# Second-residual add of the first token pair moved from the GpSimd stream to the Vector stream, in the steady loop and in the last block but one

A Trainium2 kernel in raw Bass, reviewed for correctness before it was run.

## The reference

~~~python
import numpy as np
import jax
import jax.numpy as jnp
def _softmax(x, axis=-1):
    return jax.nn.softmax(x, axis=axis)
def _gelu(x):
    return jax.nn.gelu(x, approximate=True)
def _silu(x):
    return jax.nn.silu(x)
def _sigmoid(x):
    return jax.nn.sigmoid(x)
def _layernorm(x, axis=-1, eps=1e-05):
    m = jnp.mean(x, axis=axis, keepdims=True)
    v = jnp.var(x, axis=axis, keepdims=True)
    return (x - m) / jnp.sqrt(v + eps)
def _scatter_add(tgt, idx, src, axis=0):
    return tgt.at[idx].add(src)
def _segment_sum(src, seg, n):
    return jax.ops.segment_sum(src, seg, n)
kernel_name = 'mk_seq_postln_d1_jaxref_r2_eff1e5'
def setup_inputs(seed: int=0):
    np.random.seed(seed)
    _w = jnp.asarray
    def _L0_attn_setup():
        import jax, jax.numpy as jnp
        import numpy as np
        import math
        NUM_RFS = 512
        DIM = 512
        OUT_DIM = 512
        B, S = (4, 1024)
        def _rfs(xw, ab, AB, gs):
            dot_products = jnp.einsum('...d,rd->...r', xw, ab[:, None] * gs)
            correction = (0.5 * jnp.sum(xw * xw, axis=-1))[..., None] * (ab * ab)
            return 1.0 / math.sqrt(NUM_RFS) * AB * jnp.exp(dot_products - correction)
        key = jax.random.key(seed)
        k1, k2, k3, k4 = jax.random.split(key, 4)
        x = jax.random.normal(k1, (B, S, DIM), dtype=jnp.float32) * 0.03
        input_weights = jax.random.normal(k2, (OUT_DIM, DIM), dtype=jnp.float32) * 0.03
        xis = jax.random.uniform(k3, (NUM_RFS,), dtype=jnp.float32) * 0.5
        proj_matrix = jax.random.normal(k4, (NUM_RFS, DIM), dtype=jnp.float32)
        return {'x': x, 'input_weights': input_weights, 'xis': xis, 'proj_matrix': proj_matrix}
    _L0_attn_in = _L0_attn_setup()
    def _L0_ffn_setup():
        import jax, jax.numpy as jnp
        import numpy as np
        INPUT_SIZE = 512
        OUTPUT_SIZE = 512
        key = jax.random.key(seed)
        kx, kt, kp, ktn, kpn = jax.random.split(key, 5)
        x = jax.random.normal(kx, (8, 1024, INPUT_SIZE), dtype=jnp.float32)
        theta = jax.random.normal(kt, (INPUT_SIZE, OUTPUT_SIZE), dtype=jnp.float32) * 0.02
        phi = jax.random.normal(kp, (INPUT_SIZE, OUTPUT_SIZE), dtype=jnp.float32) * 0.02
        theta_noise = jax.random.normal(ktn, (INPUT_SIZE, OUTPUT_SIZE), dtype=jnp.float32) * 0.01
        phi_noise = jax.random.normal(kpn, (INPUT_SIZE, OUTPUT_SIZE), dtype=jnp.float32) * 0.01
        return {'x': x, 'theta': theta, 'phi': phi, 'theta_noise': theta_noise, 'phi_noise': phi_noise}
    _L0_ffn_in = _L0_ffn_setup()
    _d = {'L0_attn_x': _L0_attn_in['x'], 'L0_attn_input_weights': _L0_attn_in['input_weights'], 'L0_attn_xis': _L0_attn_in['xis'], 'L0_attn_proj_matrix': _L0_attn_in['proj_matrix'], 'L0_ffn_theta': _L0_ffn_in['theta'], 'L0_ffn_phi': _L0_ffn_in['phi'], 'L0_ffn_theta_noise': _L0_ffn_in['theta_noise'], 'L0_ffn_phi_noise': _L0_ffn_in['phi_noise']}
    _x0 = _d['L0_attn_x']
    _d['L0_attn_x'] = jax.random.normal(jax.random.fold_in(jax.random.key(seed), 1), (4, 2048, 512), dtype=_x0.dtype)
    del _x0
    return _d
def reference(L0_attn_x, L0_attn_input_weights, L0_attn_xis, L0_attn_proj_matrix, L0_ffn_theta, L0_ffn_phi, L0_ffn_theta_noise, L0_ffn_phi_noise):
    def _L0_attn_ref(x, input_weights, xis, proj_matrix):
        import jax, jax.numpy as jnp
        import numpy as np
        import math
        NUM_RFS = 512
        DIM = 512
        OUT_DIM = 512
        B, S = (4, 1024)
        def _rfs(xw, ab, AB, gs):
            dot_products = jnp.einsum('...d,rd->...r', xw, ab[:, None] * gs)
            correction = (0.5 * jnp.sum(xw * xw, axis=-1))[..., None] * (ab * ab)
            return 1.0 / math.sqrt(NUM_RFS) * AB * jnp.exp(dot_products - correction)
        ab = xis
        AB = jnp.exp(xis)
        weights = _rfs(input_weights, ab, AB, proj_matrix)
        feats = _rfs(x, ab, AB, proj_matrix)
        return jnp.einsum('bsr,or->bso', feats, weights)
    def _L0_ffn_ref(x, theta, phi, theta_noise, phi_noise):
        import jax, jax.numpy as jnp
        import numpy as np
        INPUT_SIZE = 512
        OUTPUT_SIZE = 512
        real = jnp.einsum('bti,io->bto', x, jnp.cos(theta + theta_noise))
        imag = jnp.einsum('bti,io->bto', x, jnp.sin(phi + phi_noise))
        return jnp.sqrt(real * real + imag * imag)
    x = L0_attn_x
    x = _layernorm(x + _L0_attn_ref(x, L0_attn_input_weights, L0_attn_xis, L0_attn_proj_matrix), axis=-1)
    x = _layernorm(x + _L0_ffn_ref(x, L0_ffn_theta, L0_ffn_phi, L0_ffn_theta_noise, L0_ffn_phi_noise), axis=-1)
    return x
_drawn_inputs = setup_inputs
def setup_inputs(seed=0):
    import zlib
    import numpy as np
    out = dict(_drawn_inputs(seed))
    spreads = {}
    factors = {'L0_ffn_theta': 8.0, 'L0_ffn_theta_noise': 8.0}
    for name, (base, spread) in spreads.items():
        noise = np.random.default_rng([zlib.crc32(name.encode()), seed]).standard_normal(out[name].shape)
        drawn = base * np.exp(spread * noise) if base else spread * noise
        out[name] = jnp.asarray(drawn.astype(out[name].dtype))
    for name, factor in factors.items():
        out[name] = (out[name] * factor).astype(out[name].dtype)
    return out
~~~

## The kernel before

This version passed the check below.

Parts that the change does not touch are left out, as marked.

~~~python
from contextlib import ExitStack
import numpy as np
import concourse.bass as bass
from concourse import mybir
P = 128
ALU = mybir.AluOpType
ACT = mybir.ActivationFunctionType
F32 = mybir.dt.float32
F32R = mybir.dt.float32r
EPS = 1e-5
TWO_PI_A = 6.28125
TWO_PI_B = float(np.float32(2 * np.pi - TWO_PI_A))
ROUNDER = 1.5 * 2.0**23
PI_INSIDE = float(np.nextafter(np.float32(np.pi), np.float32(0)))
HALF_PI = float(np.float32(np.pi / 2))
def build(nc, xT, x, wT, xis, gsT, theta, phi, theta_noise, phi_noise, out):
    T, D = x.shape
    R = gsT.shape[1]
    O = wT.shape[1]
    B = 512
    NB = T // B
    C = D // P
    H = C // 2
    Q = H * P
# ... lines 25 to 29 left out
    turned_dram = [nc.dram_tensor(f"turned_pair_{p}", (2 * D, P), F32, kind="Internal").ap() for p in range(2)]
    norms_dram = [nc.dram_tensor(f"token_norms_{k}", (B,), F32, kind="Internal").ap() for k in range(2)]
    with ExitStack() as ctx:
        sb = lambda name, shape, dt=F32: ctx.enter_context(nc.sbuf_tensor(name, shape, dt))
        def sb_two_views(name, shape):
            with nc.sbuf_tensor(f"plain_{name}", shape, F32) as plain:
                pass
            return sb(name, shape, F32R), plain
        bank = lambda name: ctx.enter_context(nc.psum_tensor(name, [P, 512], F32))
        sem = lambda name: ctx.enter_context(nc.semaphore(name))
# ... lines 40 to 92 left out
        AB = sb("AB", [P, C])
# ... lines 94 to 146 left out
        U_copied, W_copied = sem("U_copied"), sem("W_copied")
        neg_mean2_made, shift2_made, damp_made = sem("neg_mean2_made"), sem("shift2_made"), sem("damp_made")
        chunk_sums_made, mean_done = sem("chunk_sums_made"), sem("mean_done")
        total_hi_made, total_lo_made = sem("total_hi_made"), sem("total_lo_made")
# ... lines 151 to 164 left out
        WARM_UP = 9
        TURN_CREDIT = 2
        SQUARE_CREDIT = 2 * C
        STORE_CREDIT = 16
        PHASE_ORDER = [(j, part) for js in (range(H), range(H, C)) for part in range(2) for j in js]
        PHASE_ORDER_FIRST = [(j, part) for part in range(2) for j in range(C)]
        PLAIN = 2
        PAIRED_ORDER = [(0, "M1"), (0, "M7"), (0, "M2"), (0, "M6"), (0, "M4"), (0, "M5"), (1, "M1"),
                        (0, "M3"), (1, "M7"), (1, "M6"), (1, "M2"), (1, "M5"), (1, "M4"), (1, "M3")]
        SPLIT_ORDER = [(0, "M1"), (0, "M7"), (0, "M2"), (0, "M6"), (0, "M4"), (0, "M5"), (0, "M3")]
        ALONE_ORDER = ["M1", "M7", "M6", "M2", "M5", "M4", "M3"]
        QUARTERS = len(ALONE_ORDER)
        JOIN_ORDER = ["V", "C11", "C22", "C21"]
        JOINS = len(JOIN_ORDER)
        HALF_SUMS = ["S1", "S2", "S3", "S4"]
        QUARTER_SUMS = ["T1", "T4", "T3", "T2"]
        SUMS_ORDER = ["T1", "T3", "T2", "T4"]
# ... lines 182 to 190 left out
        NORMS_ON_PE = 2
        norm_ps = [turn_ps[1], token_ps[0]]
        FIRST_EXPONENTS = [(0, 0), (0, 1), (0, 2), (1, 0), (0, 3), (1, 1), (1, 2), (1, 3)]
        first_phase_ps = [token_ps, turn_ps + project_ps]
        wide_project_ps = project_ps + turn_ps
        BANKS = [{"sum": four[0], "M7": four[1], "M2": four[2], "M4": four[3]} for four in (token_ps, wide_project_ps)]
# ... lines 197 to 296 left out
                sp.dma_start(out_tiles[NB - 1][i], o_tile[:, i, :]).then_inc(out_stored[i], 16)
            sp.wait_ge(last_out_made, 1)
            sp.dma_start(out_tiles[NB - 1][2], z[:, 0, :]).then_inc(last_stored, 16)
            sp.wait_ge(last_stored, 32)
            for k in range(2):
                sp.wait_ge(out_stored[k], STORE_CREDIT + 16 * (NB * C // 2 - 1))
        @block.gpsimd
        def _(pool):
            pool.memset(norm_col[:, :, :], 0.0).then_inc(columns_cleared, 1)
            pool.memset(neg_half[:, :], -0.5).then_inc(exponent_set, 1)
            pool.memset(eps[:, :], EPS).then_inc(exponent_set, 1)
            pool.memset(minus_one[:, :], -1.0).then_inc(exponent_set, 1)
            pool.memset(root_d[:, :], float(D)**0.5).then_inc(exponent_set, 1)
            pool.memset(ident[:, :], 0.0).then_inc(ident_made, 1)
            pool.wait_ge(ident_made, 1)
            pool.affine_select(out=ident[:, :], in_=ident[:, :], compare_op=ALU.not_equal, fill=1.0,
                               base=0, pattern=[[-1, P]], channel_multiplier=1).then_inc(ident_made, 1)
            for c in range(C):
                pool.wait_ge(wT_hi_made if c else wT_first_hi_made, max(c, 1))
                pool.tensor_tensor(turned(zT_lo, c), z[:, c, :], turned(zT_hi, c).bitcast(F32), ALU.subtract).then_inc(wT_lo_made, 1)
            def add_noise(buf, c, noise, loaded, n):
                pool.wait_ge(loaded[c], 16)
                pool.dma_start(buf[:, c, :], by_chunk(noise)[:, c, :], accum_op=ALU.add).then_inc(noise_added[n + c], 16)
            steps = 0
            def count_turns(angles, whole_turns, c, n, offset):
                nonlocal steps
                angle, turns = angles[:, c, :], whole_turns[:, c, :]
                pool.wait_ge(noise_added[n + c], 16)
                if offset:
                    pool.tensor_scalar(angle, angle, offset, 1.0, ALU.add, ALU.mult).then_inc(trig_step, 1)
                    steps += 1
                    pool.wait_ge(trig_step, steps)
                pool.tensor_scalar(turns, angle, 1.0 / (2 * np.pi), ROUNDER, ALU.mult, ALU.add).then_inc(trig_step, 1)
                steps += 1
                pool.wait_ge(trig_step, steps)
                if n:
                    pool.tensor_scalar(turns, turns, -ROUNDER, -TWO_PI_A, ALU.add, ALU.mult).then_inc(turns_made, 1)
                    return
                pool.tensor_scalar(turns, turns, -ROUNDER, -TWO_PI_A, ALU.add, ALU.mult).then_inc(trig_step, 1)
                steps += 1
                pool.wait_ge(trig_step, steps)
                pool.tensor_tensor(angle, angle, turns, ALU.add).then_inc(turns_made, 1)
            for c in range(C):
                add_noise(theta_angle, c, theta_noise, theta_loaded, 0)
            for c in range(C - 1):
                count_turns(theta_angle, theta_turns, c, 0, HALF_PI)
            for c in range(C):
                add_noise(phi_angle, c, phi_noise, phi_loaded, C)
            def root2(b, j):
                n = C * b + j + 1
                pool.wait_ge(mv2_made, n)
                pool.wait_ge(damp_made, 2 * (b + 1))
                pool.tensor_tensor(var_eps2[:, j:j + 1], mv2[:, j, 1:2], damp[:, j:j + 1], ALU.add).then_inc(var2_made, 1)
                pool.wait_ge(var2_made, n)
                pool.tensor_tensor(rstd2[:, j:j + 1], var_eps2[:, j:j + 1], neg_half[:, 0:1], ALU.pow).then_inc(rstd2_made, 1)
            def make_damp(b, var_made):
                pool.wait_ge(var_made, C * (b - 1) if var_made is mv_made else C * (b + 1))
                pool.tensor_tensor(damp[:, :], mv[:, :, 1], eps[:, :], ALU.add).then_inc(damp_made, 1)
                pool.wait_ge(damp_made, 2 * b + 1)
                pool.tensor_tensor(damp[:, :], damp[:, :], eps[:, :], ALU.mult).then_inc(damp_made, 1)
            def sum_chunks(k, raw):
                pool.wait_ge(sine_made, 4 * C)
                pool.tensor_tensor(chunk_sums[k], raw[:, 0:H, :], raw[:, H:C, :], ALU.add).then_inc(chunk_sums_made, 1)
                pool.wait_ge(chunk_sums_made, 2 * k + 1)
                pool.tensor_tensor(chunk_sums[k][:, 0, :], chunk_sums[k][:, 0, :], chunk_sums[k][:, 1, :],
                                   ALU.add).then_inc(chunk_sums_made, 1)
            def pair_sum(b, p):
                pool.wait_ge(square_done, 2 * C * b + C * p + C + SQUARE_CREDIT)
                pool.tensor_tensor(parts[:, p, :, 0, :], parts[:, p, :, 0, :], parts[:, p, :, 1, :], ALU.add).then_inc(sum_made, 2)
            def pair_residual2(b, p):
                pool.wait_ge(mag_made, C * b + 2 * p + 2)
                pool.tensor_tensor(parts[:, p, :, 0, :], z[:, 2 * p:2 * p + 2, :], parts[:, p, :, 0, :], ALU.add).then_inc(y2_made, 2)
            def pair_scale2(b, p):
                n = C * b + 2 * p + 2
                both = slice(2 * p, 2 * p + 2)
                pool.wait_ge(mv2_made, n)
                pool.wait_ge(damp_made, 2 * b + 2)
                pool.tensor_tensor(var_eps2[:, both], mv2[:, both, 1], damp[:, both], ALU.add).then_inc(var2_made, 2)
                pool.tensor_tensor(neg_mean2[:, both], mv2[:, both, 0], minus_one[:, :], ALU.mult).then_inc(neg_mean2_made, 2)
                pool.wait_ge(var2_made, n)
                pool.tensor_tensor(rstd2[:, both], var_eps2[:, both], neg_half[:, :], ALU.pow).then_inc(rstd2_made, 2)
                pool.wait_ge(rstd2_made, n)
                pool.wait_ge(neg_mean2_made, n - C)
                pool.tensor_tensor(shift2[:, both], neg_mean2[:, both], rstd2[:, both], ALU.mult).then_inc(shift2_made, 2)
            pool.wait_ge(exponent_set, 4)
            count_turns(theta_angle, theta_turns, 3, 0, HALF_PI)
            pool.wait_ge(squares_made, 2 * C)
            pool.wait_ge(xT_lo_made, C)
            for c in range(C):
                count_turns(phi_angle, phi_turns, c, C, 0.0)
            make_damp(0, first_var_made)
            sum_chunks(0, theta_turns)
            sum_chunks(1, phi_turns)
            for j in range(C):
                root2(0, j)
            make_damp(1, first_var_made)
            def step(b, behind_plain=False):
                if not behind_plain:
                    pair_sum(b - 1, 1)
                pair_scale2(b - 1, 0)
                pair_scale2(b - 1, 1)
                make_damp(b, mv_made)
                pair_residual2(b, 0)
            step(PLAIN, behind_plain=True)
            with pool.Fori(PLAIN + 1, NB - 1) as b:
                step(b)
            b = NB - 1
            pair_scale2(b - 1, 0)
            pair_scale2(b - 1, 1)
            make_damp(b, mv_made)
            def residual_tile(n, j):
                pool.wait_ge(mag_made, C * b + n + 1)
                pool.tensor_tensor(parts[:, j // 2, j % 2, 0, :], last_z[:, j, :], parts[:, j // 2, j % 2, 0, :],
                                   ALU.add).then_inc(last_residual_made, 1)
            def scale_tile(n, j, mean_scale):
                one = slice(j, j + 1)
                pool.wait_ge(damp_made, 2 * b + 2)
                pool.tensor_tensor(var_eps2[:, one], mv2[:, j, 1:2], damp[:, one], ALU.add).then_inc(var2_made, 1)
                pool.tensor_tensor(neg_mean2[:, one], mv2[:, j, 0:1], mean_scale, ALU.mult).then_inc(neg_mean2_made, 1)
                pool.wait_ge(var2_made, C * b + n + 1)
                pool.tensor_tensor(rstd2[:, one], var_eps2[:, one], neg_half[:, 0:1], ALU.pow).then_inc(rstd2_made, 1)
                pool.wait_ge(rstd2_made, C * b + n + 1)
                pool.wait_ge(neg_mean2_made, C * (b - 1) + n + 1)
                pool.tensor_tensor(shift2[:, one], neg_mean2[:, one], rstd2[:, one], ALU.mult).then_inc(shift2_made, 1)
            residual_tile(0, 1)
            residual_tile(1, 0)
            for n, j in enumerate((1, 0, 3)):
                pool.wait_ge(mv2_made, C * b + n + 1)
                scale_tile(n, j, minus_one[:, 0:1])
        @block.scalar
        def _(act):
            act.sem_inc(square_done, SQUARE_CREDIT)
            for c in range(C):
                act.dma_start(z[:, c, :], by_chunk(wT)[:, c, :]).then_inc(wT_loaded[c], 16)
            def sum_square(q, j, slot, k):
                n = C * (q - NORMS_ON_PE) + j
                if not (isinstance(q, int) and n == 0):
                    act.wait_ge(sumsq_done, n)
                nc.scalar.activation(unused[:, :], x_tok[:, slot, j, :], ACT.Square,
                                     accum_out=norm_col[:, k, j:j + 1]).then_inc(sumsq_done, 1)
            def square_columns(q, c, src):
                nc.scalar.activation(squares[q][c], src[:, c, :], ACT.Square).then_inc(squares_made, 1)
            def copy_norms(q):
                act.wait_ge(norm_done, q + 1)
                nc.scalar.activation(norm_bc[:, q % 2, :], norm_ps[q][:, :], ACT.Copy).then_inc(norm_copied, 1)
            def round_total(n, made, count):
                act.wait_ge(made, count)
                nc.scalar.activation(total_hi[n], totals[n][:, 0, :], ACT.Copy).then_inc(total_hi_made, 1)
            def split_hi(b, raw):
                if b:
                    act.wait_ge(xT_loaded, 16 * b)
                for c in range(C):
                    if b == 0:
                        act.wait_ge(xT_first_loaded[c], 16)
                    if b == 0 and c == H:
                        round_total(0, squares_summed, 3)
                    nc.scalar.activation(xT_hi[:, c, :], raw[:, c, :], ACT.Copy).then_inc(xT_hi_made, 1)
            for c in range(C):
                act.wait_ge(gs_loaded[c], 16)
                nc.scalar.activation(gs_hi[:, c, :], gs_raw[:, c, :], ACT.Copy).then_inc(gs_hi_made, 1)
                act.wait_ge(wT_loaded[c], 16)
                if c:
                    nc.scalar.activation(turned(zT_hi, c), z[:, c, :], ACT.Copy).then_inc(wT_hi_made, 1)
                square_columns(0, c, z)
            act.wait_ge(xis_loaded, 16)
            nc.scalar.activation(AB[:, :], ab[:, :], ACT.Exp).then_inc(AB_made, 1)
            split_hi(0, xT_first)
            for c in range(C):
                square_columns(1, c, xT_first)
            copy_norms(0)
            def weights(j, n):
                k = n % 2
                act.wait_ge(expo_made, n + 1)
                nc.scalar.activation(W_raw[:, k, :], expo[:, k, :], ACT.Exp, scale=ab[:, j:j + 1]).then_inc(exp_done, 2)
                act.wait_ge(exp_done, 2 * (n + 1))
                act.wait_ge(W_scale_made, 1)
                nc.scalar.activation(W_hi[:, j, :], W_raw[:, k, :], ACT.Copy,
                                     scale=W_scale[:, j:j + 1]).then_inc(W_hi_made, 1)
            def features(n, j, k=None):
                exponents = F_raw[:, j, :] if k is None else expo[:, k, :]
                act.wait_ge(expo_made, n + 1)
                nc.scalar.activation(F_hi[:, j, :], exponents, ACT.Exp, scale=ab[:, j:j + 1]).then_inc(exp_done, 1)
                nc.scalar.activation(F_raw[:, j, :], exponents, ACT.Exp, scale=ab[:, j:j + 1]).then_inc(exp_done, 1)
            for n, (q, j) in enumerate(FIRST_EXPONENTS):
                if q == 0:
                    weights(j, n)
                else:
                    if j == 0:
                        copy_norms(1)
                    features(n, j, n % 2)
            act.wait_ge(project_done, 2 * C)
            act.wait_ge(columns_cleared, 1)
            act.wait_ge(x_loaded[1], 16)
            for j in range(C):
                sum_square(2, j, 1, 0)
            split_hi(1, xT_second)
            def sine(angles, raw, c, hi, n):
                act.wait_ge(angle_made, n + c + 1)
                nc.scalar.activation(hi, angles[:, c, :], ACT.Sin).then_inc(sine_made, 1)
                nc.scalar.activation(raw[:, c, :], angles[:, c, :], ACT.Sin).then_inc(sine_made, 1)
            def cosine(c):
                sine(theta_angle, theta_turns, c, cos_hi[:, c, :], 0)
            def round_columns(h):
                both = slice(H * h, H * h + H)
                nc.scalar.activation(xT_hi[:, both, :], xT_raw[:, both, :], ACT.Copy).then_inc(xT_hi_made, H)
# ... lines 502 to 578 left out
            def second_step():
# ... lines 580 to 586 left out
                def second_variance(j):
                    n = C * b + j
                    act.wait_ge(neg_mean1_made, n + 1)
                    act.wait_ge(first_var_made, n)
                    act.wait_ge(damp_made, 1)
                    nc.scalar.activation(o_tile[:, 1, :], z[:, j, :], ACT.Square, scale=float(D)**-0.5,
                                         bias=neg_mean1[:, j:j + 1], accum_out=mv[:, j, 1:2]).then_inc(first_var_made, 1)
# ... lines 594 to 779 left out
        def _(pe):
# ... lines 781 to 933 left out
            RIGHT = {"M1": quarter(cos_hi, cos_lo, 0), "M2": quarter(cos_hi, cos_lo, H), "M3": quarter(low_sin_hi, low_sin_lo, 0),
                     "M4": quarter_sum("T4"), "M5": quarter_sum("T1"), "M6": quarter_sum("T2"), "M7": quarter_sum("T3")}
            LEFT = {"M1": 0, "M2": 1, "M4": 2, "M5": 3, "M6": 4, "M7": 5, "M3": 6}
            OPENS = ["M1", "M7", "M2", "M4"]
# ... lines 938 to 1012 left out
        def _(dve):
# ... lines 1014 to 1138 left out
            def next_exponent(b, slot, j, banks=project_ps + project_ps):
                if j >= 2:
                    dve.wait_ge(exp_done, 2 * (C * (b + 2) + j - 1))
                exponent(C * (b + 2) + j, j, slot, banks[j], expo[:, j % 2, :])
            def pair_stats2(b, p, i):
                dve.wait_ge(y2_made, C * b + 2 * p + 2)
                nc.vector.bn_stats(stats2[:, 2 * p + i, :], parts[:, p, i, 0, :]).then_inc(stats2_made, 1)
# ... lines 1146 to 1210 left out
            def second_step():
# ... lines 1212 to 1253 left out
                first_moments2(0)
                first_moments2(1)
                split_features(C * (b + 2) + 3, 3)
                upper_cos, lower_cos, upper_sin, lower_sin = [plain_T_lo[:, H * k:H * k + H, :] for k in range(4)]
                T1, T4, T3, T2 = upper_cos, lower_cos, upper_sin, lower_sin
                tt(T1, upper_sin, upper_cos, ALU.subtract).then_inc(sums_made, 1)
                dve.wait_ge(sums_made, 1)
                tt(T3, lower_sin, upper_sin, ALU.subtract).then_inc(sums_made, 1)
                dve.wait_ge(first_var_made, 2 * C)
                first_norm2(0)
                first_norm2(1)
                dve.wait_ge(sums_made, 2)
                tt(T2, lower_sin, T1, ALU.subtract).then_inc(sums_made, 1)
                dve.wait_ge(sums_made, 3)
                tt(T4, lower_cos, T2, ALU.subtract).then_inc(sums_made, 1)
                first_stats2(2)
                first_stats2(3)
                first_moments2(2)
                first_moments2(3)
                def split_sums(name):
                    k = QUARTER_SUMS.index(name)
                    both = slice(H * k, H * k + H)
                    dve.wait_ge(sums_hi_made, SUMS_ORDER.index(name) + 1)
                    lower(T_lo[:, both, :], plain_T_lo[:, both, :], T_hi[:, both, :]).then_inc(T_made, 1)
                split_sums("T1")
                pair_sum(b, 0)
                split_sums("T3")
                turn_norms(b + 3, 0)
                first_norm2(2)
                first_norm2(3)
                split_sums("T2")
                pair_residual2(b, 0)
                split_sums("T4")
                pair_sum(b, 1)
                split_columns(b + 2, 0)
            def pair_sum(b, p):
                dve.wait_ge(square_done, 2 * C * b + C * p + C + SQUARE_CREDIT)
                tt(parts[:, p, :, 0, :], parts[:, p, :, 0, :], parts[:, p, :, 1, :], ALU.add).then_inc(sum_made, 2)
            def pair_residual2(b, p):
                dve.wait_ge(mag_made, C * b + 2 * p + 2)
                tt(parts[:, p, :, 0, :], z[:, 2 * p:2 * p + 2, :], parts[:, p, :, 0, :], ALU.add).then_inc(y2_made, 2)
            def turn_squares(b, p, src=z, squares=turned_squares):
                both = slice(2 * p, 2 * p + 2)
                dve.wait_ge(y_made, C * b + 2 * p + 2)
                nc.vector.transpose(squares[p], src[:, both, :]).then_inc(squares_turned, 1)
            def landed_half_sums(b, p, raws=pair_raw):
                n = 8 * (b - PLAIN) + 4 * p
                raw = raws[p]
                A11, A12, A21, A22 = [raw[:, k * Q:(k + 1) * Q] for k in (0, 1, 6, 2)]
                S1, S2, S3, S4 = [raw[:, (3 + k) * Q:(4 + k) * Q] for k in range(4)]
                dve.wait_ge(halves_landed[p], 48 * (b - PLAIN + 1))
                tt(S1, A22, A21, ALU.add).then_inc(half_sums_made, 1)
                tt(S3, A11, A21, ALU.subtract).then_inc(half_sums_made, 1)
                dve.wait_ge(half_sums_made, n + 1)
                tt(S2, S1, A11, ALU.subtract).then_inc(half_sums_made, 1)
                dve.wait_ge(half_sums_made, n + 3)
                tt(S4, A12, S2, ALU.subtract).then_inc(half_sums_made, 1)
            def split_halves(b, p, his=pair_hi, los=pair_lo, raws=pair_raw):
                dve.wait_ge(halves_hi_made, 2 * (b - PLAIN) + p + 1)
                dve.wait_ge(half_sums_made, 8 * (b - PLAIN) + 4 * p + 4)
                lower(los[p][:, 0:3 * Q], raws[p][:, 0:3 * Q], his[p][:, 0:3 * Q]).then_inc(halves_lo_made, 1)
            def split_half_sums(b, p, his=pair_hi, los=pair_lo, raws=pair_raw):
                dve.wait_ge(half_sums_hi_made, 2 * (b - PLAIN) + p + 1)
                lower(los[p][:, 3 * Q:7 * Q], raws[p][:, 3 * Q:7 * Q], his[p][:, 3 * Q:7 * Q]).then_inc(half_sums_lo_made, 1)
            def join_V(b, p, bank, place, **how):
                dve.wait_ge(U_copied, 2 * (b - PLAIN) + p + 1)
                dve.wait_ge(quarter_done, quarters_done(b, p, "M7", **how))
                tt(place[:, 1, 0, :], BANKS[bank]["M7"][:, :], place[:, 1, 0, :], ALU.add).then_inc(joined, 1)
            def join_C11(b, p, bank, place, **how):
                dve.wait_ge(first_copied, 2 * (b - PLAIN) + p + 1)
                dve.wait_ge(quarter_done, quarters_done(b, p, "M2", **how))
                tt(place[:, 0, 0, :], BANKS[bank]["M2"][:, :], place[:, 0, 0, :], ALU.add).then_inc(joined, 1)
            def join_C22(b, p, bank, place):
                dve.wait_ge(W_copied, 2 * (b - PLAIN) + p + 1)
                tt(place[:, 1, 1, :], BANKS[bank]["M7"][:, :], place[:, 1, 1, :], ALU.add).then_inc(joined, 1)
            def join_C21(b, p, bank, place, **how):
                dve.wait_ge(joined, joins_done(b, p, "V"))
                dve.wait_ge(quarter_done, quarters_done(b, p, "M4", **how))
                tt(place[:, 1, 0, :], BANKS[bank]["M4"][:, :], place[:, 1, 0, :], ALU.add).then_inc(joined, 1)
            def open_step(b, pair, slot, behind_plain=False):
                dve.wait_ge(x_loaded[slot], 16 * (pair + 1))
                if behind_plain:
                    dve.wait_ge(y2_made, C * (b - 1) + 2)
                    residual1(b, slot, 0)
                    pair_stats2(b - 1, 0, 0)
                    residual1(b, slot, 1)
                    turn_squares(b, 0)
                    split_columns(b + 1, 1)
                    pair_stats2(b - 1, 0, 1)
                    pair_stats2_made(b - 1, 0)
                    stats1(b, 0)
                    pair_moments2(0)
                    stats1_made(b, 0)
                    dve.wait_ge(damp_made, 2 * b - 1)
                    moments1(0)
                else:
                    pair_stats2(b - 1, 0, 1)
                    pair_stats2_made(b - 1, 0)
                    residual1(b, slot, 0)
                    pair_moments2(0)
                    stats1(b, 0)
                    stats1_made(b, 0)
                    residual1(b, slot, 1)
                    moments1(0)
                    turn_squares(b, 0)
                pair_residual2(b - 1, 1)
                pair_stats2(b - 1, 1, 0)
                residual1(b, slot, 2)
                pair_stats2(b - 1, 1, 1)
                pair_stats2_made(b - 1, 1)
                stats1(b, 1)
                pair_moments2(1)
                stats1_made(b, 1)
                residual1(b, slot, 3)
                moments1(1)
                turn_squares(b, 1)
                stats1(b, 2)
                stats1_made(b, 2)
                stats1(b, 3)
                moments1(2)
                stats1_made(b, 3)
                dve.wait_ge(norms_loaded, 16 * (b + 2 - NORMS_ON_PE + 1))
                next_exponent(b, slot, 0, wide_project_ps)
                moments1(3)
                next_exponent(b, slot, 1, wide_project_ps)
                landed_half_sums(b, 0)
                split_halves(b, 0)
                next_exponent(b, slot, 2, wide_project_ps)
                split_half_sums(b, 0)
                next_exponent(b, slot, 3, wide_project_ps)
            def step(b, pair, slot, behind_plain=False):
                first, second = parts[:, 0], parts[:, 1]
                open_step(b, pair, slot, behind_plain)
                landed_half_sums(b, 1)
                split_halves(b, 1)
                split_feature_pair(C * (b + 2) + 1, 0)
                split_feature_pair(C * (b + 2) + 3, 1)
                split_half_sums(b, 1)
                join_V(b, 0, 0, first)
                join_C11(b, 0, 0, first)
                join_C22(b, 0, 0, first)
                join_C21(b, 0, 0, first)
                join_V(b, 1, 1, second)
                pair_sum(b, 0)
                join_C11(b, 1, 1, second)
                turn_norms(b + 3, 1 - slot)
                join_C22(b, 1, 1, second)
                join_C21(b, 1, 1, second)
                split_columns(b + 2, 0)
                split_columns(b + 2, 1)
                pair_stats2(b, 0, 0)
            def last_steps():
                e, b = NB - 2, NB - 1
                first, second = parts[:, 0], parts[:, 1]
                open_step(e, NB // 2 - 1, 0)
                def sum_tile(p, i, squares):
                    dve.wait_ge(square_done, 2 * C * b + SQUARE_CREDIT + squares)
                    tile = halves_of(p, True)[:, i]
                    tt(tile[:, 0, :], tile[:, 0, :], tile[:, 1, :], ALU.add).then_inc(sum_made, 1)
                def residual_tile(p, i, n):
                    dve.wait_ge(mag_made, C * b + n + 3)
                    tile = halves_of(p, True)[:, i, 0, :]
                    tt(tile, last_z[:, 2 * p + i, :], tile, ALU.add).then_inc(y2_made, 1)
                def stats_tile(j, made, n):
                    dve.wait_ge(made, n)
                    nc.vector.bn_stats(stats2[:, j, :], halves_of(j // 2, True)[:, j % 2, 0, :]).then_inc(stats2_made, 1)
                def moments_tile(n, j):
                    dve.wait_ge(stats2_made, C * b + n + 1)
                    moments(j, stats2, mv2, mv2_made)
                split_feature_pair(C * (e + 2) + 1, 0)
                split_feature_pair(C * (e + 2) + 3, 1)
                landed_half_sums(e, 1)
                split_halves(e, 1)
                split_half_sums(e, 1)
                join_V(e, 0, 0, first, split=True)
                join_C11(e, 0, 0, first, split=True)
                join_C22(e, 0, 0, first)
                join_C21(e, 0, 0, first, split=True)
                dve.wait_ge(x_loaded[1], 16 * (NB // 2))
                residual1(b, 1, 0, last_z, wide_project_ps)
                stats1(b, 0, last_z)
                pair_sum(e, 0)
                residual1(b, 1, 1, last_z, wide_project_ps)
                turn_squares(b, 0, last_z, last_squares)
                stats1(b, 1, last_z)
                residual1(b, 1, 2, last_z, wide_project_ps)
                pair_stats2(e, 0, 0)
                pair_stats2(e, 0, 1)
                pair_stats2_made(e, 0)
                residual1(b, 1, 3, last_z, wide_project_ps)
                pair_moments2(0)
                turn_squares(b, 1, last_z, last_squares)
                stats1(b, 2, last_z)
                stats1(b, 3, last_z)
                for j in range(C):
                    stats1_made(b, j)
                    moments1(j)
                join_V(e, 1, 0, second, alone=True)
                join_C11(e, 1, 0, second, alone=True)
                landed_half_sums(b, 0, last_raw)
                split_halves(b, 0, last_hi, last_lo, last_raw)
                join_C22(e, 1, 0, second)
                split_half_sums(b, 0, last_hi, last_lo, last_raw)
                join_C21(e, 1, 0, second, alone=True)
                landed_half_sums(b, 1, last_raw)
                pair_sum(e, 1)
                split_halves(b, 1, last_hi, last_lo, last_raw)
                join_V(b, 0, 1, first, alone=True)
                split_half_sums(b, 1, last_hi, last_lo, last_raw)
                join_C11(b, 0, 1, first, alone=True)
                pair_residual2(e, 1)
                join_C22(b, 0, 1, first)
                join_C21(b, 0, 1, first, alone=True)
                pair_stats2(e, 1, 0)
                pair_stats2(e, 1, 1)
                pair_stats2_made(e, 1)
                sum_tile(0, 1, 4)
                pair_moments2(1)
                sum_tile(0, 0, 4)
                join_V(b, 1, 0, last_parts, alone=True)
                join_C11(b, 1, 0, last_parts, alone=True)
                stats_tile(1, last_residual_made, 1)
                moments_tile(0, 1)
                join_C22(b, 1, 0, last_parts)
                join_C21(b, 1, 0, last_parts, alone=True)
                stats_tile(0, last_residual_made, 2)
                moments_tile(1, 0)
                sum_tile(1, 1, 7)
                sum_tile(1, 0, 8)
                residual_tile(1, 1, 0)
                residual_tile(1, 0, 1)
                stats_tile(3, y2_made, C * b + 1)
                moments_tile(2, 3)
                stats_tile(2, y2_made, C * b + 2)
                moments_tile(3, 2)
                dve.wait_ge(last_deviation_made, 1)
                nc.vector.reciprocal(rstd2[:, 2:3], rstd2[:, 2:3]).then_inc(last_root_made, 1)
                normalise(1, 2, z[:, 0, :], last_parts[:, 0, 0, :], last_root_made, mv2, rstd2, last_out_made)
            first_step()
            second_step()
            for slot in range(2):
                step(PLAIN + slot, 1, slot, behind_plain=(slot == 0))
            with dve.Fori(2, NB // 2 - 1) as pair:
                for slot in range(2):
                    step(pair * 2 + slot, pair, slot)
            last_steps()
def kernel(**inputs):
    import concourse.bacc as _bacc
    from concourse.bass_utils import run_bass_kernel_spmd as _run
    x = np.asarray(inputs["L0_attn_x"])
    tokens = x.reshape(-1, x.shape[-1])
    w = np.asarray(inputs["L0_attn_input_weights"])
    gs = np.asarray(inputs["L0_attn_proj_matrix"])
    laid = {
        "xT": tokens.T, "x": tokens, "wT": w.T, "xis": inputs["L0_attn_xis"], "gsT": gs.T,
        "theta": inputs["L0_ffn_theta"], "phi": inputs["L0_ffn_phi"],
        "theta_noise": inputs["L0_ffn_theta_noise"], "phi_noise": inputs["L0_ffn_phi_noise"],
    }
    nc = _bacc.Bacc("TRN2", target_bir_lowering=False, num_devices=1)
    arrays, args = {}, []
    for name, a in laid.items():
        a = np.ascontiguousarray(a)
        arrays[f"in_{name}"] = a
        args.append(nc.dram_tensor(f"in_{name}", a.shape, mybir.dt.from_np(a.dtype), kind="ExternalInput").ap())
    args.append(nc.dram_tensor("out_tokens", tokens.shape, F32, kind="ExternalOutput").ap())
    build(nc, *args)
    r = _run(nc, [arrays], core_ids=[0])
    return r.results[0]["out_tokens"].reshape(x.shape)
~~~

## The change

The second residual of a block's first pair, `z + magnitude`, leaves the GpSimd step and joins the Vector program, which already does the second pair. GpSimd then only sums pair 1, makes the layer-norm scales and makes `damp`, so it no longer stands between the magnitude and `pair_stats2`. Vector used to learn through `y2_made` that `make_damp` had read `mv`. Two direct waits on `damp_made` now state that order, and `pair_stats2(b, 0, 0)` moves between the two `split_columns` calls.

~~~diff
--- before.py
+++ after.py
@@ -395,9 +395,8 @@
                     pair_sum(b - 1, 1)
                 pair_scale2(b - 1, 0)
                 pair_scale2(b - 1, 1)
                 make_damp(b, mv_made)
-                pair_residual2(b, 0)
             step(PLAIN, behind_plain=True)
             with pool.Fori(PLAIN + 1, NB - 1) as b:
                 step(b)
             b = NB - 1
@@ -1352,8 +1351,9 @@
                     residual1(b, slot, 0)
                     pair_moments2(0)
                     stats1(b, 0)
                     stats1_made(b, 0)
+                    dve.wait_ge(damp_made, 2 * b - 1)
                     residual1(b, slot, 1)
                     moments1(0)
                     turn_squares(b, 0)
                 pair_residual2(b - 1, 1)
@@ -1398,11 +1398,12 @@
                 join_C11(b, 1, 1, second)
                 turn_norms(b + 3, 1 - slot)
                 join_C22(b, 1, 1, second)
                 join_C21(b, 1, 1, second)
+                pair_residual2(b, 0)
                 split_columns(b + 2, 0)
+                pair_stats2(b, 0, 0)
                 split_columns(b + 2, 1)
-                pair_stats2(b, 0, 0)
             def last_steps():
                 e, b = NB - 2, NB - 1
                 first, second = parts[:, 0], parts[:, 1]
                 open_step(e, NB // 2 - 1, 0)
@@ -1436,16 +1437,18 @@
                 residual1(b, 1, 1, last_z, wide_project_ps)
                 turn_squares(b, 0, last_z, last_squares)
                 stats1(b, 1, last_z)
                 residual1(b, 1, 2, last_z, wide_project_ps)
+                pair_residual2(e, 0)
                 pair_stats2(e, 0, 0)
                 pair_stats2(e, 0, 1)
                 pair_stats2_made(e, 0)
                 residual1(b, 1, 3, last_z, wide_project_ps)
                 pair_moments2(0)
                 turn_squares(b, 1, last_z, last_squares)
                 stats1(b, 2, last_z)
                 stats1(b, 3, last_z)
+                dve.wait_ge(damp_made, 2 * b)
                 for j in range(C):
                     stats1_made(b, j)
                     moments1(j)
                 join_V(e, 1, 0, second, alone=True)
~~~

## The check

The check is the build for the chip, then a run in the instruction-level simulator with its race detector on. The run must end, and the outputs must be finite and agree with the reference within bounds. The ways it can end:

A. it passes
B. a data race: two accesses to the same memory (SBUF, PSUM or DRAM) that nothing orders, a PSUM bank conflict among them
C. a semaphore race: a wait that different increments can meet, or an increment or clear that is not ordered with a wait and can change what the wait sees
D. deadlock or hang: instructions wait on each other for ever, whether the build finds the cycle, the simulator stops, or the run times out
E. NaN or inf turns up in an output or on the way
F. wrong values: finite, but they differ from the reference by more than the check allows
G. a read of memory that was never written or still holds another tile's data, or an access out of bounds
H. the build refuses the kernel: no space, an operand or instruction that the hardware rules do not allow, or a check of the builder such as low-precision accumulation
I. the chip stops the program with an error

## The review, before the run

**Coverage of blocks.** T is 8192, so NB is 16. The GpSimd step ran `pair_residual2(b, 0)` for b = 2 and, through `Fori(PLAIN + 1, NB - 1)`, for 3..14. Vector's `step` covers 2 and 3, then pair 2..6 gives 4..13, and `last_steps` adds e = 14. Every block is done once. `y2_made` still rises by 2 per pair and reaches 60 before block 15, which the waits on `C * b + 1` and `C * b + 2` expect.

**`mv`, written by Vector and read by `make_damp`.** This order came from GpSimd's `y2_made` increment and is now lost. Its replacement is `dve.wait_ge(damp_made, 2 * b - 1)` before `moments1(0)`. For b = 3 it needs 5, the first increment of `make_damp(2)`. For b = 14 it needs 27, from `make_damp(13)`. In the tail, `2 * b` = 30 means that both operations of `make_damp(14)` are done. The plain branch already had its own wait. No cycle arises: `make_damp(b-1)` needs only moments from `open_step(b-1)`.

**`mv2`, written by `pair_moments2(0)` and read by `pair_scale2`.** This place deserves the least trust. The old `y2_made` wait also proved that `pair_scale2(b-2, ·)` had read `mv2`, and the new `damp_made` wait stands after `pair_moments2(0)`.
- Another chain remains. Block b-2's scales feed the normalisation that reads `parts`. That must come before the copies of block b-1 into `parts`.
- Vector waits for those copies (`U_copied`, `first_copied`) in the joins of b-1, before `open_step(b)`.
- `shift2` is made only after waits on `var2_made` and `neg_mean2_made`, so both reads of `mv2` are complete. The normalisation is in ScalarE code not shown; no visible Vector or GpSimd steady step contains it.

**`rstd2`, `shift2`, `neg_mean2`.** GpSimd no longer waits for `mag_made` before overwriting them. `pair_scale2(b, p)` still waits for `mv2_made`, which follows stats, `y2_made`, and Vector's own `mag_made` wait. The order survives.

**`sum_made`, incremented by two engines.** GpSimd's `pair_sum(b, 1)` used to follow `mag_made` of pair 0. Now it waits only for `square_done` = 8b + 16. Could its +2 meet ScalarE's wait for pair 0?
- All four pair 1 squares must be done, and these need `join_C11`, `join_C22` and `join_C21` of (b, 1).
- Vector issues those after `pair_sum(b, 0)` and completes in order, so Vector's +2 lands first.
- The code already relies on in-order Vector increments: S1 and S3 are both in flight when `half_sums_made` is awaited at n + 1.

**`parts` and `z`.** `pair_residual2(b, 0)` waits for `mag_made` = 4b + 2. The Trainium skill's VectorE page says that program order alone does not make a read after write on that engine safe. Here `pair_stats2` waits for `y2_made` each time. `residual1(b+1, slot, 0)` overwrites `z` only after that wait in `open_step`. In the tail, `last_z` is a separate buffer. GpSimd's earlier `pair_sum(b, 1)` touches only `parts[:, 1]`.

**Deadlock.** Vector now waits for pair 0's magnitude before `split_columns(b + 2, ·)`. That magnitude needs `pair_sum(b, 0)`, and all joins of b come earlier in Vector's order. A cycle would need ScalarE to wait for block b+2's columns or projection before the magnitude of b. Its features of b+2 come after both magnitudes, since `open_step(b+1)` awaits pair 1's before the exponents. `second_step` already puts the residual before `split_columns`. In the tail, the add replaces a wait at the same place.

**Remaining points.** Operands have the same shapes, start partition and fp32 dtype; only the engine differs, so the numerics stay. `2 * b - 1` is an ordinary expression in the loop variable. No memory or semaphore is added.

Chances: A 0.81, B 0.07, C 0.05, D 0.04, E 0.005, F 0.01, G 0.005, H 0.005, I 0.005.

Forecast: A

## The result

The version passed the check. It also gave the right result on a Trainium2 chip.

## An earlier try

An earlier version of this change failed with a data race:

~~~text
RaceCondition: Single-core race (core 0)
WRITE(mv) without proper synchronization with prior op READ(mv) which is Pool instruction #73, but this WRITE is only synchronized with Pool instructions through #72.
Prior Instruction I-584 :  PL TensorTensor wait:S[mv_made]>=4 out=[dt.float32@damp_set:[[4, 128], [1, 4]]] in=[dt.float32@mv_set+1:[[8, 128], [2, 4]], dt.float32@eps_set:[[4, 128], [1, 4]]] op=AluOpType.add  update:S[damp_made]++1
Current Instruction I-3388 : DVE BNStatsAggregate out=[dt.float32@mv_set:[[8, 128], [1, 2]]] in=[dt.float32@stats_set:[[24, 128], [1, 6]]]  update:S[mv_made]++1
~~~

From that version to this one:

~~~diff
--- before.py
+++ after.py
@@ -1346,18 +1346,19 @@
                     dve.wait_ge(damp_made, 2 * b - 1)
                     moments1(0)
                 else:
                     pair_stats2(b - 1, 0, 1)
                     pair_stats2_made(b - 1, 0)
                     residual1(b, slot, 0)
                     pair_moments2(0)
                     stats1(b, 0)
                     stats1_made(b, 0)
+                    dve.wait_ge(damp_made, 2 * b - 1)
                     residual1(b, slot, 1)
                     moments1(0)
                     turn_squares(b, 0)
                 pair_residual2(b - 1, 1)
                 pair_stats2(b - 1, 1, 0)
                 residual1(b, slot, 2)
                 pair_stats2(b - 1, 1, 1)
                 pair_stats2_made(b - 1, 1)
                 stats1(b, 1)
@@ -1440,18 +1441,19 @@
                 pair_residual2(e, 0)
                 pair_stats2(e, 0, 0)
                 pair_stats2(e, 0, 1)
                 pair_stats2_made(e, 0)
                 residual1(b, 1, 3, last_z, wide_project_ps)
                 pair_moments2(0)
                 turn_squares(b, 1, last_z, last_squares)
                 stats1(b, 2, last_z)
                 stats1(b, 3, last_z)
+                dve.wait_ge(damp_made, 2 * b)
                 for j in range(C):
                     stats1_made(b, j)
                     moments1(j)
                 join_V(e, 1, 0, second, alone=True)
                 join_C11(e, 1, 0, second, alone=True)
                 landed_half_sums(b, 0, last_raw)
                 split_halves(b, 0, last_hi, last_lo, last_raw)
                 join_C22(e, 1, 0, second)
                 split_half_sums(b, 0, last_hi, last_lo, last_raw)
~~~

## Which parts matter

Each of these was run through the same check:

- the change without its part at lines 399 to 399 (from `pair_residual2(b, 0)`) of the kernel before: failed with a data race ("RaceCondition: Single-core race (core 0) / READ(plain_late) without proper synchronization with prior op WRITE(plain_late) which is Pool instruction #75, but this READ is only synchronized with Pool instructions through #72. / Prior Instruction I-588 :  PL TensorTensor out=[dt.float32@plain_late_set:[[4096, 128], [1, 1024]]] in=[dt.float32@z_set:[[2048, 128], [1, 1024]], dt.float32@plain_late_set:[[4096, 128], [1, 1024]]] op=AluOpType.add  update:S[y2_made]+=2")
- the change without its part at lines 1356 to 1356 (from `residual1(b, slot, 1)`) of the kernel before: failed with a data race ("RaceCondition: Single-core race (core 0) / WRITE(mv) without proper synchronization with prior op READ(mv) which is Pool instruction #73, but this WRITE is only synchronized with Pool instructions through #72. / Prior Instruction I-584 :  PL TensorTensor wait:S[mv_made]>=4 out=[dt.float32@damp_set:[[4, 128], [1, 4]]] in=[dt.float32@mv_set+1:[[8, 128], [2, 4]], dt.float32@eps_set:[[4, 128], [1, 4]]] op=AluOpType.add  update:S[damp_made]++1")
- the change without its part at lines 1448 to 1448 (from `for j in range(C):`) of the kernel before: failed with a data race ("RaceCondition: Single-core race (core 0) / WRITE(mv) without proper synchronization with prior op READ(mv) which is Pool instruction #205, but this WRITE is only synchronized with Pool instructions through #204. / Prior Instruction I-631 :  PL TensorTensor wait:S[mv_made]>=R[Pool_tmp_600] out=[dt.float32@damp_set:[[4, 128], [1, 4]]] in=[dt.float32@mv_set+1:[[8, 128], [2, 4]], dt.float32@eps_set:[[4, 128], [1, 4]]] op=AluOpType.add  update:S[damp_made]++1")

## Why

**What the move takes away.** Before the change, `step` on GpSimd ended with `make_damp(b, mv_made)` and then `pair_residual2(b, 0)`. A Vector wait on `y2_made` therefore also proved that `make_damp` had read `mv`. With the add on Vector, that proof is gone. `moments1` overwrites `mv`, so the order must be stated directly.

**`mv` in the loop.** The new line is `dve.wait_ge(damp_made, 2 * b - 1)` in the `else` branch of `open_step`.
- Each `make_damp` adds 2 to `damp_made`, and only its first operation reads `mv`. For b = 3 the wait needs 5: `make_damp(0)` and `make_damp(1)` give 4, and the first operation of `make_damp(2)` gives the fifth.
- The run without this line failed with the same race as the earlier try. The prior read there is I-584, with `wait:S[mv_made]>=4`. That is `C * (b - 1)` for b = 2, so it is the read in `make_damp(2)`.

**`mv` in the tail.** The line is `dve.wait_ge(damp_made, 2 * b)`, which is 30 for b = 15: all of `make_damp(0)` to `make_damp(14)`.
- The run without it named Pool instruction #205. The operations of `make_damp(2)` are #73 and #74, and a loop trip has 11 operations (one sum, eight scales, two damps). The first damp operation of trip b is then #84 + 11(b − 3), which gives #205 for b = 14.
- By the same count the wait in `open_step` for b = 14, which is 27, reaches only `make_damp(13)`. The tail needs its own line. A value of 28 would also stop at `make_damp(13)` (not run).

**`mv2`.** Vector's `pair_moments2(0)` stands before the new wait, so it needs another order against `pair_scale2`.
- The failing runs say that the Vector write was already synchronised through #72 and through #204. By the count above these are the `shift2` operations of `pair_scale2(1, 1)` and `pair_scale2(13, 1)`, the last ones before each damp.
- The reported write stands a little after `pair_moments2(0)`, so this supports the separate chain without fully proving it there. The passing run reported no race on `mv2`.

**The add done exactly once.** Vector's `step` covers blocks 2 to 13 and `last_steps` covers 14.
- The run that left the call on GpSimd as well failed on `plain_late`, with the GpSimd add, I-588, as the prior write. With both adds, `y2_made` receives two increments of 2 for pair 0, so Vector's own add can satisfy the wait in `pair_stats2` while the GpSimd add is unordered. Vector's add also reads these bytes behind `mag_made` alone, and the message as printed does not show which read it caught.
- Leaving out `pair_residual2(e, 0)` in the tail would, on the lines shown, leave `y2_made` at 56. Vector's next wait needs 58, and the later visible increments stand behind it: a hang (not run).

**No cycle.** On GpSimd `make_damp(b - 1)` stands behind the scales of b − 2 and, in the loop, `pair_sum(b - 2, 1)`. The moments (`mv2_made`, `mv_made`) come from Vector by the end of `open_step(b - 1)`, and `square_done` comes from ScalarE code left out above. The waits in `open_step(b)` and in the tail stand later in Vector's order.

**Not settled.** The code that waits on `sum_made`, which two engines increment, is left out above. The passing run shows no semaphore race there, but not by what margin. No run shows whether the move of `pair_stats2(b, 0, 0)` matters to correctness.

## On a chip

The result states that this version also gave the right values on a Trainium2 chip. The Trainium skill's page on VectorE perf modes says that program order alone can let a same-engine read see stale data; the code closes that for the read of the moved add's output in `pair_stats2`, which waits on `y2_made`. Nothing shown tells whether the move makes the kernel faster.

## The review in hindsight

The forecast of A was right. The step that decided it was seeing that GpSimd's `y2_made` increment had also ordered `make_damp`'s read of `mv`, and then checking both replacement waits with numbers: 5 for b = 3, 27 for b = 14 and 30 in the tail. The runs without either wait fail on exactly that read.

The review also asked whether `mv2` had lost its order, since `pair_moments2(0)` stands before the new wait. It argued that a chain through the normalisation and the copies into `parts` remains. The failing runs fit this: at the reported write, a little after `pair_moments2(0)`, Vector was already synchronised through the last `shift2` operation before each damp. The hidden ScalarE code kept this from being certain, and the review said so.

Counting blocks 2 to 14 once each was also needed, as the run with the add on both engines shows.

## What to carry to other kernels

When an instruction moves from one engine to another, list everything that its semaphore increment proved about earlier instructions of the old engine, not only the data it wrote. For each buffer that those earlier instructions read or wrote, find the later conflicting access and the wait that still orders the two. Check too which later instructions of the old engine the moved instruction's own wait held back. Do this separately for the loop and for the tail, because each here needed its own wait and failed without it. Also check that the old copy is gone, since a second increment can satisfy a wait too early.
